# Start-up reordering: value-weight centring, the routing rank matmuls, and token scatters split into smaller batches across the first three steps

A Trainium2 kernel in raw Bass, reviewed for correctness before it was run.

## The reference

~~~python
import numpy as np
import jax
import jax.numpy as jnp
def _softmax(x, axis=-1):
    return jax.nn.softmax(x, axis=axis)
def _gelu(x):
    return jax.nn.gelu(x, approximate=True)
def _silu(x):
    return jax.nn.silu(x)
def _sigmoid(x):
    return jax.nn.sigmoid(x)
def _layernorm(x, axis=-1, eps=1e-05):
    m = jnp.mean(x, axis=axis, keepdims=True)
    v = jnp.var(x, axis=axis, keepdims=True)
    return (x - m) / jnp.sqrt(v + eps)
def _scatter_add(tgt, idx, src, axis=0):
    return tgt.at[idx].add(src)
def _segment_sum(src, seg, n):
    return jax.ops.segment_sum(src, seg, n)
kernel_name = 'mk_prb_d1_jaxref_r8_1e1753'
def setup_inputs(seed: int=0):
    np.random.seed(seed)
    _w = jnp.asarray
    def _L0_attn_setup():
        import jax, jax.numpy as jnp
        import numpy as np
        L, D, F, H = (4, 128, 256, 8)
        DH = D // H
        EPS = 1e-05
        def _layer_norm(x, scale, bias):
            mu = x.mean(-1, keepdims=True)
            var = x.var(-1, keepdims=True)
            return (x - mu) * jax.lax.rsqrt(var + EPS) * scale + bias
        def _rotate(x, cos, sin):
            x1, x2 = (x[..., 0::2], x[..., 1::2])
            r1 = x1 * cos - x2 * sin
            r2 = x1 * sin + x2 * cos
            return jnp.stack([r1, r2], axis=-1).reshape(x.shape)
        def _decay_matrix(S):
            gammas = 1.0 - jnp.exp(jnp.linspace(np.log(1 / 32), np.log(1 / 64), H)).astype(jnp.float32)
            n = jnp.arange(S)
            diff = (n[:, None] - n[None, :]).astype(jnp.float32)
            pw = jnp.exp(jnp.clip(diff, 0.0)[None] * jnp.log(gammas)[:, None, None])
            return jnp.where(diff[None] >= 0, pw, 0.0)
        def _retention(x, Wq, Wk, Wv, Wg, Wo, gn_s, gn_b, Dm, cos, sin):
            B, S, _ = x.shape
            Q = (x @ Wq).reshape(B, S, H, DH)
            K = (x @ Wk).reshape(B, S, H, DH)
            V = (x @ Wv).reshape(B, S, H, DH)
            Q = _rotate(Q, cos, sin)
            K = _rotate(K, cos, -sin)
            att = jnp.einsum('bnhd,bmhd->bhnm', Q, K) * Dm
            Y = jnp.einsum('bhnm,bmhd->bnhd', att, V)
            mu = Y.mean(-1, keepdims=True)
            var = Y.var(-1, keepdims=True)
            Y = (Y - mu) * jax.lax.rsqrt(var + EPS)
            Y = Y.reshape(B, S, D) * gn_s + gn_b
            G = jax.nn.swish(x @ Wg)
            return G * Y @ Wo
        key = jax.random.key(seed)
        ks = jax.random.split(key, 8)
        B, S = (4, 128)
        sd = 1.0 / np.sqrt(D)
        sf = 1.0 / np.sqrt(F)
        return {'X': jax.random.normal(ks[0], (B, S, D), jnp.float32), 'Wq': jax.random.normal(ks[1], (L, D, D), jnp.float32) * sd, 'Wk': jax.random.normal(ks[2], (L, D, D), jnp.float32) * sd, 'Wv': jax.random.normal(ks[3], (L, D, D), jnp.float32) * sd, 'Wg': jax.random.normal(ks[4], (L, D, D), jnp.float32) * sd, 'Wo': jax.random.normal(ks[5], (L, D, D), jnp.float32) * sd, 'W1': jax.random.normal(ks[6], (L, D, F), jnp.float32) * sd, 'W2': jax.random.normal(ks[7], (L, F, D), jnp.float32) * sf, 'ln_scale': jnp.ones((D,), jnp.float32), 'ln_bias': jnp.zeros((D,), jnp.float32), 'gn_scale': jnp.ones((L, D), jnp.float32), 'gn_bias': jnp.zeros((L, D), jnp.float32)}
    _L0_attn_in = _L0_attn_setup()
    def _L0_ffn_setup():
        import jax, jax.numpy as jnp
        import numpy as np
        CAPACITY_FACTOR = 1.25
        key = jax.random.key(seed)
        k1, k2, k3, k4 = jax.random.split(key, 4)
        B, T, D, F, E = (4, 512, 128, 512, 8)
        s = 0.02
        return {'x': jax.random.normal(k1, (B, T, D), dtype=jnp.float32), 'wg': jax.random.normal(k2, (D, E), dtype=jnp.float32) * s, 'W1': jax.random.normal(k3, (E, D, F), dtype=jnp.float32) * s, 'b1': jnp.zeros((E, F), dtype=jnp.float32), 'W2': jax.random.normal(k4, (E, F, D), dtype=jnp.float32) * s, 'b2': jnp.zeros((E, D), dtype=jnp.float32)}
    _L0_ffn_in = _L0_ffn_setup()
    _d = {'L0_attn_X': _L0_attn_in['X'], 'L0_attn_Wq': _L0_attn_in['Wq'], 'L0_attn_Wk': _L0_attn_in['Wk'], 'L0_attn_Wv': _L0_attn_in['Wv'], 'L0_attn_Wg': _L0_attn_in['Wg'], 'L0_attn_Wo': _L0_attn_in['Wo'], 'L0_attn_W1': _L0_attn_in['W1'], 'L0_attn_W2': _L0_attn_in['W2'], 'L0_attn_ln_scale': _L0_attn_in['ln_scale'], 'L0_attn_ln_bias': _L0_attn_in['ln_bias'], 'L0_attn_gn_scale': _L0_attn_in['gn_scale'], 'L0_attn_gn_bias': _L0_attn_in['gn_bias'], 'L0_ffn_wg': _L0_ffn_in['wg'], 'L0_ffn_W1': _L0_ffn_in['W1'], 'L0_ffn_b1': _L0_ffn_in['b1'], 'L0_ffn_W2': _L0_ffn_in['W2'], 'L0_ffn_b2': _L0_ffn_in['b2']}
    _x0 = _d['L0_attn_X']
    _d['L0_attn_X'] = jax.random.normal(jax.random.fold_in(jax.random.key(seed), 1), (2, 2048, 128), dtype=_x0.dtype)
    del _x0
    return _d
def reference(L0_attn_X, L0_attn_Wq, L0_attn_Wk, L0_attn_Wv, L0_attn_Wg, L0_attn_Wo, L0_attn_W1, L0_attn_W2, L0_attn_ln_scale, L0_attn_ln_bias, L0_attn_gn_scale, L0_attn_gn_bias, L0_ffn_wg, L0_ffn_W1, L0_ffn_b1, L0_ffn_W2, L0_ffn_b2):
    def _L0_attn_ref(X, Wq, Wk, Wv, Wg, Wo, W1, W2, ln_scale, ln_bias, gn_scale, gn_bias):
        import jax, jax.numpy as jnp
        import numpy as np
        L, D, F, H = (4, 128, 256, 8)
        DH = D // H
        EPS = 1e-05
        def _layer_norm(x, scale, bias):
            mu = x.mean(-1, keepdims=True)
            var = x.var(-1, keepdims=True)
            return (x - mu) * jax.lax.rsqrt(var + EPS) * scale + bias
        def _rotate(x, cos, sin):
            x1, x2 = (x[..., 0::2], x[..., 1::2])
            r1 = x1 * cos - x2 * sin
            r2 = x1 * sin + x2 * cos
            return jnp.stack([r1, r2], axis=-1).reshape(x.shape)
        def _decay_matrix(S):
            gammas = 1.0 - jnp.exp(jnp.linspace(np.log(1 / 32), np.log(1 / 64), H)).astype(jnp.float32)
            n = jnp.arange(S)
            diff = (n[:, None] - n[None, :]).astype(jnp.float32)
            pw = jnp.exp(jnp.clip(diff, 0.0)[None] * jnp.log(gammas)[:, None, None])
            return jnp.where(diff[None] >= 0, pw, 0.0)
        def _retention(x, Wq, Wk, Wv, Wg, Wo, gn_s, gn_b, Dm, cos, sin):
            B, S, _ = x.shape
            Q = (x @ Wq).reshape(B, S, H, DH)
            K = (x @ Wk).reshape(B, S, H, DH)
            V = (x @ Wv).reshape(B, S, H, DH)
            Q = _rotate(Q, cos, sin)
            K = _rotate(K, cos, -sin)
            att = jnp.einsum('bnhd,bmhd->bhnm', Q, K) * Dm
            Y = jnp.einsum('bhnm,bmhd->bnhd', att, V)
            mu = Y.mean(-1, keepdims=True)
            var = Y.var(-1, keepdims=True)
            Y = (Y - mu) * jax.lax.rsqrt(var + EPS)
            Y = Y.reshape(B, S, D) * gn_s + gn_b
            G = jax.nn.swish(x @ Wg)
            return G * Y @ Wo
        B, S, _ = X.shape
        pos = jnp.arange(S, dtype=jnp.float32)
        inv_freq = 1.0 / 10000.0 ** (jnp.arange(0, DH, 2, dtype=jnp.float32) / DH)
        ang = pos[:, None] * inv_freq[None, :]
        cos = jnp.cos(ang)[None, :, None, :]
        sin = jnp.sin(ang)[None, :, None, :]
        Dm = _decay_matrix(S)
        for i in range(L):
            Yr = _retention(_layer_norm(X, ln_scale, ln_bias), Wq[i], Wk[i], Wv[i], Wg[i], Wo[i], gn_scale[i], gn_bias[i], Dm, cos, sin) + X
            X = jax.nn.gelu(_layer_norm(Yr, ln_scale, ln_bias) @ W1[i]) @ W2[i] + Yr
        return X
    def _L0_ffn_ref(x, wg, W1, b1, W2, b2):
        import jax, jax.numpy as jnp
        import numpy as np
        CAPACITY_FACTOR = 1.25
        B, T, D = x.shape
        E = wg.shape[1]
        N = B * T
        capacity = int(N / E * CAPACITY_FACTOR) + 1
        xf = x.reshape(N, D)
        logits = xf @ wg
        scores = jax.nn.softmax(logits, axis=-1)
        top1 = jnp.argmax(scores, axis=-1)
        combine_w = jnp.take_along_axis(scores, top1[:, None], axis=1)[:, 0]
        oh = jax.nn.one_hot(top1, E, dtype=jnp.int32)
        rank = jnp.take_along_axis(jnp.cumsum(oh, axis=0), top1[:, None], axis=1)[:, 0] - 1
        valid = rank < capacity
        trash = E * capacity
        slot = jnp.where(valid, top1 * capacity + rank, trash)
        buf = jnp.zeros((E * capacity + 1, D), dtype=x.dtype).at[slot].set(xf)
        eb = buf[:E * capacity].reshape(E, capacity, D)
        h = jax.nn.gelu(jnp.einsum('ecd,edf->ecf', eb, W1) + b1[:, None, :], approximate=False)
        y = jnp.einsum('ecf,efd->ecd', h, W2) + b2[:, None, :]
        yf = y.reshape(E * capacity, D)
        gathered = yf[jnp.minimum(slot, E * capacity - 1)]
        out_flat = jnp.where(valid[:, None], gathered, 0.0) * combine_w[:, None]
        return out_flat.reshape(B, T, D)
    x = L0_attn_X
    xn = _layernorm(x, axis=-1)
    x = x + _L0_attn_ref(xn, L0_attn_Wq, L0_attn_Wk, L0_attn_Wv, L0_attn_Wg, L0_attn_Wo, L0_attn_W1, L0_attn_W2, L0_attn_ln_scale, L0_attn_ln_bias, L0_attn_gn_scale, L0_attn_gn_bias) + _L0_ffn_ref(xn, L0_ffn_wg, L0_ffn_W1, L0_ffn_b1, L0_ffn_W2, L0_ffn_b2)
    return x
_drawn_inputs = setup_inputs
def setup_inputs(seed=0):
    import zlib
    import numpy as np
    out = dict(_drawn_inputs(seed))
    spreads = {'L0_attn_ln_scale': (1.0, 0.2),
     'L0_attn_ln_bias': (0.0, 0.1),
     'L0_attn_gn_scale': (1.0, 0.2),
     'L0_attn_gn_bias': (0.0, 0.1),
     'L0_ffn_b1': (0.0, 0.8),
     'L0_ffn_b2': (0.0, 0.8)}
    factors = {'L0_ffn_wg': 8.0, 'L0_ffn_W1': 8.0, 'L0_ffn_W2': 8.0}
    for name, (base, spread) in spreads.items():
        noise = np.random.default_rng([zlib.crc32(name.encode()), seed]).standard_normal(out[name].shape)
        drawn = base * np.exp(spread * noise) if base else spread * noise
        out[name] = jnp.asarray(drawn.astype(out[name].dtype))
    for name, factor in factors.items():
        out[name] = (out[name] * factor).astype(out[name].dtype)
    return out
~~~

## The kernel before

This version passed the check below.

Parts that the change does not touch are left out, as marked.

~~~python
from contextlib import ExitStack
import numpy as np
import concourse.bass as bass
from concourse import mybir
from concourse.alu_op_type import AluOpType as ALU
F32 = mybir.dt.float32
I32 = mybir.dt.int32
U32 = mybir.dt.uint32
ACT = mybir.ActivationFunctionType
AX = mybir.AxisListType
P = 128
GC = 4
GT = GC * P
HP = P // 2
EPS = 1e-5
IDENT = 0
TRI = IDENT + P
CAUSAL = TRI + P
ONES = CAUSAL + HP
BLOCKDEC = ONES + P
HEADMASK = BLOCKDEC + P
BLOCKMEAN = HEADMASK + 4
DECAY = BLOCKMEAN + 8
KEEP = DECAY + 1
DECKEEP = KEEP + 4
REVEXP = DECKEEP + 4
NOTFIRST = REVEXP + 8
CONSTS = NOTFIRST + 8 * 32
def shape_constants(S, H, DH):
    D = H * DH
# ... lines 31 to 55 left out
    c[:, CAUSAL:CAUSAL + HP] = np.tile(np.triu(np.ones((HP, HP))), (2, 1))
# ... lines 57 to 67 left out
    c[:, NOTFIRST:] = np.tile(np.arange(32) > 0, 8)
    return c, rope_c, rope_s
def retention_moe(nc, x, wqkv, wg, wo, w1, w2, ln, gn, gate, ew1, eb1, ew2, eb2,
                  consts, rope_c, rope_s, out):
    NTOK, D = x.shape
    NCH = NTOK // P
    NG = NCH // GC
    SCH = rope_c.shape[1]
    L = wo.shape[1]
    H, DH = 8, 16
    E, _, FE = ew1.shape
    FB = FE // P
    CAP = int(NTOK / E * 1.25) + 1
    FULL = CAP // P
    TAIL = CAP - FULL * P
    assert D == P and TAIL == 1 and FULL == 5 and NG == 8 and L == 4
    STEPS = L * NG
    FIRST, LAST = 2, STEPS - 3
    UNROLL = 4
    assert (LAST - FIRST + 1) % UNROLL == 0
    PARAMS = 16 * 8
    FIRST_GROUPS = ((0, 1, 2), (3, 4, 5), (6, 7))
    with ExitStack() as ctx:
        def sb(name, shape, dt=F32):
            return ctx.enter_context(nc.sbuf_tensor(name, shape, dt))
        def sem(name):
            return ctx.enter_context(nc.semaphore(name))
        def sems(name, n):
            return [sem(f"{name}{i}") for i in range(n)]
        bank = [ctx.enter_context(nc.psum_tensor(f"bank{i}", [P, 512], F32)) for i in range(8)]
        cst = sb("cst", [P, CONSTS])
        ident, tri, ones = (cst[:, o:o + P] for o in (IDENT, TRI, ONES))
        causal = cst[:, CAUSAL:CAUSAL + HP]
        blockdec = cst[:, BLOCKDEC:BLOCKDEC + P]
        blockmean = cst[:, BLOCKMEAN:BLOCKMEAN + H]
        xin = sb("xin", [P, NCH, D])
        res = sb("res", [P, NCH, D])
        ropec = sb("ropec", [P, SCH, 2 * D])
        ropes = sb("ropes", [P, SCH, 2 * D])
# ... lines 107 to 167 left out
        e_xT = [e_room[:, 21 * 256 + CAP * k:21 * 256 + CAP * (k + 1)] for k in range(2)]
        routed = room(0, NCH - (LAST + 1 - FIRST), D)
        gt = {n: room(8 + i, 256) for i, n in enumerate(
            ("logit", "shifted", "exp", "equal", "score", "onehot", "scan", "rank"))}
        g_prod = room(16, 256)
        xnT = [room(17 + 2 * k, GT) for k in range(2)]
        lT = [room(21 + 2 * k, GT)[0:E, :] for k in range(2)]
        slot_x = nc.dram_tensor("slot_x", [E * CAP, D], F32, kind="Internal").ap()
        slot_y = nc.dram_tensor("slot_y", [E * CAP, D], F32, kind="Internal").ap()
        x_dram = x.rearrange("(c p) d -> p c d", p=P)
        out_dram = out.rearrange("(c p) d -> p c d", p=P)
        d_const, d_gate, d_params, d_zero = (sem(n) for n in ("d_const", "d_gate", "d_params", "d_zero"))
        d_rope = sems("d_rope", 2)
        d_scatter, d_gather, d_gather_last = sems("d_scatter", len(FIRST_GROUPS)), sem("d_gather"), sem("d_gather_last")
        d_x = sems("d_x", 4)
        d_ew, d_ex, d_ey = sems("d_ew", 2), sems("d_ex", 2), sems("d_ey", 2)
        d_out = sem("d_out")
        zeroed, cleared, v_centred, prepared, ln0_var, ln0_rstd, ln0_done = (
            sem(n) for n in ("zeroed", "cleared", "v_centred", "prepared", "ln0_var", "ln0_rstd", "ln0_done"))
        g_xT_psum, g_xT_ready, g_lT_psum, g_lT_ready, g_logits, g_shifted, g_exp, g_onehot, g_ranks, g_slots, \
            chained = (sem(n) for n in ("g_xT_psum", "g_xT_ready", "g_lT_psum", "g_lT_ready", "g_logits",
                                        "g_shifted", "g_exp", "g_onehot", "g_ranks", "g_slots", "chained"))
        e_rows_psum, e_xT_ready, e_y_psum, e_y_ready = (
            sems(n, 2) for n in ("e_rows_psum", "e_xT_ready", "e_y_psum", "e_y_ready"))
        e_ha_psum, e_hb_psum, e_ha_ready, e_hb_ready = (
            sems(n, FB) for n in ("e_ha_psum", "e_hb_psum", "e_ha_ready", "e_hb_ready"))
        t1_psum, t2_psum, var_psum, g_psum, vt_psum, w1a_psum, w1b_psum, rt_psum, w2_psum, wo_psum, \
            tq_psum, tk_psum, y_psum = (sem(n + "_psum") for n in (
                "t1", "t2", "var", "g", "vt", "w1a", "w1b", "rt", "w2", "wo", "tq", "tk", "y"))
        xhat_ready, xT_ready, x2hat_ready, x2T_ready, var8_ready, gate_ready, vare_ready, rstd_ready, \
# ... lines 198 to 209 left out
        USES = [
# ... lines 211 to 214 left out
        PLACE = {name: i for i, (name, _, _) in enumerate(USES)}
# ... lines 216 to 287 left out
        def _(sp):
            sp.dma_start(cst[:], consts).then_inc(d_const, 16)
            for k in range(4):
                sp.dma_start(xin[:, cols(k, 8), :], x_dram[:, cols(k, 8), :]).then_inc(d_x[k], 16)
            sp.wait_ge(zeroed, 1)
            slot_rows = slot_x.rearrange("r d -> (r d)").rearrange("(p k) -> p k", p=P)
            for k in range(E * CAP * D // P // CAP):
                sp.dma_start(slot_rows[:, cols(k, CAP)], zeros[:, :]).then_inc(d_zero, 16)
            def load_weights(e, par):
                a = ew1[bass.ds(e, 1)] if not isinstance(e, int) else ew1[e:e + 1]
                b = ew2[bass.ds(e, 1)] if not isinstance(e, int) else ew2[e:e + 1]
                sp.dma_start(e_w1[par], a.rearrange("a p f -> (a p) f")).then_inc(d_ew[par], 16)
                sp.dma_start(e_w2[par], b.rearrange("a (f p) d -> p (a f) d", p=P)).then_inc(d_ew[par], 16)
            def load_bias(e, par):
                d = eb2[bass.ds(e, 1)] if not isinstance(e, int) else eb2[e:e + 1]
                sp.dma_start(e_b2[par], d.rearrange("a d -> (a d)").partition_broadcast(P)).then_inc(d_ew[par], 16)
            slot_tiles = slot_x.rearrange("(e r) d -> e r d", e=E)
            def load_rows(e, par):
                src = slot_tiles[e:e + 1] if isinstance(e, int) else slot_tiles[bass.ds(e, 1)]
                sp.dma_start(e_x[par][:, 0:FULL, :], src[:, 0:FULL * P, :].rearrange(
                    "a (i p) d -> p (a i) d", p=P)).then_inc(d_ex[par], 16)
                sp.dma_start(e_x[par][0:1, FULL, :], src[:, FULL * P:CAP, :].rearrange(
                    "a r d -> (a r) d")).then_inc(d_ex[par], 16)
            load_weights(0, 0)
            load_weights(1, 1)
            for k, groups in enumerate(FIRST_GROUPS):
                sp.wait_ge(d_scatter[k], len(groups) * 16 * GC)
            for e in range(2):
                load_rows(e, e)
                load_bias(e, e)
            with sp.Fori(0, (E - 2) // 2) as i:
                for k in range(2):
                    e = i * 2 + k
                    sp.wait_ge(e_rows_psum[1], e + 1)
                    load_rows(e + 2, k)
                    sp.wait_ge(e_y_ready[1], e + 1)
                    load_weights(e + 2, k)
                    load_bias(e + 2, k)
            for g in range(NG):
                if g < NG - GC:
                    sp.wait_ge(out_ready, g + 1)
                else:
                    sp.wait_ge(ffn_added, STEPS - NG + g + 1)
                sp.dma_start(out_dram[:, cols(g, GC), :], xin[:, cols(g, GC), :]).then_inc(d_out, 16)
            sp.wait_ge(d_out, 16 * NG)
        @block.tensor
        def _(pe):
            def transpose(dst, src, last=None):
                mm = pe.transpose(dst, src, ident[0:src.shape[0], 0:src.shape[0]])
                if last is not None:
                    mm.then_inc(last, 1)
            def mm(dst, lhsT, rhs, start=True, stop=True):
                return pe.matmul(dst, lhsT, rhs, start=start, stop=stop)
            pe.wait_ge(d_const, 16)
            for i in range(NG + 2):
                g = i
                if g < NG:
                    if g % 2 == 0:
                        pe.wait_ge(ln0_done, g // 2 + 1)
                    if g >= 2:
                        pe.wait_ge(g_xT_ready, g - 1)
                    for j in range(GC):
                        transpose(bank[g % 2][:, cols(j)], res[:, GC * g + j, :], g_xT_psum if j == GC - 1 else None)
                g = i - 1
                if 0 <= g < NG:
# ... lines 353 to 355 left out
                    if g >= 2:
                        pe.wait_ge(g_lT_ready, g - 1)
                    mm(bank[2 + g % 2][0:E, :], gw_sb[:, :], xnT[g % 2]).then_inc(g_lT_psum, 1)
                g = i - 2
                if g >= 0:
                    pe.wait_ge(g_lT_ready, g + 1)
                    for j in range(GC):
                        c = GC * g + j
                        transpose(bank[4][:, cols(c, E)], lT[g % 2][:, cols(j)], g_logits if c == NCH - 1 else None)
            pe.wait_ge(g_onehot, 1)
            mm(bank[0][:, 0:256], tri, gt["onehot"])
            mm(bank[1][:, 0:256], ones, gt["onehot"]).then_inc(g_ranks, 1)
            def expert(e, par, n):
                def rows(x, parity, k):
                    pe.wait_ge(d_ex[parity], k)
                    for i in range(GC):
                        transpose(bank[0][:, cols(i)], x[:, i, :], e_rows_psum[0] if i == GC - 1 else None)
                    transpose(bank[1][:, 0:P], x[:, GC, :])
                    mm(bank[1][:, P:P + 1], x[0:1, FULL, :], ones[0:1, 0:1]).then_inc(e_rows_psum[1], 1)
                first = isinstance(e, int) and e == 0
                final = isinstance(e, int) and e == E - 1
                half = (e >> 1) if not isinstance(e, int) else e // 2
                if first:
                    rows(e_x[0], 0, 32)
                pe.wait_ge(d_ew[par], (half + 1) * 48)
                for f in range(FB):
# ... lines 382 to 384 left out
                    need(pe, e_ha_ready[(f + 2) % FB], n(0) if f >= 2 else n(-1))
                    mm(bank[2 + f % 2][:, :], w, e_xT[par][:, 0:GT]).then_inc(e_ha_psum[f], 1)
                    if f == 0:
                        pe.wait_ge(e_xT_ready[1], n(0))
                    need(pe, e_hb_ready[(f + 2) % FB], n(0) if f >= 2 else n(-1))
                    mm(bank[4 + f % 2][:, 0:CAP - GT], w, e_xT[par][:, GT:CAP]).then_inc(e_hb_psum[f], 1)
                if not final:
                    rows(e_x[1 - par], 1 - par, (((e + 1) >> 1) + 1) * 32)
# ... lines 393 to 418 left out
            def project(t, n, j):
                need(pe, qkv_read[(j + 3) % GC], n(1) if j else n(0))
                if isinstance(t, int) and t == -1 and j == 0:
                    pe.wait_ge(v_centred, 1)
                mm(bank[2][:, 0:3 * P], xT[:, cols(j)], row(wqkv_all, layer_of(t + 1))).then_inc(qkv_psum[j], 1)
            halves = [slice(0, HP), slice(HP, P)]
            def scores(t, par, n, j):
                need_alone(pe, probs_ready[(j + 3) % GC], n(0) if j else n(-1))
                if j == 0:
                    if isinstance(t, int) and t == 0:
                        pe.wait_ge(g_slots, 1)
                    for s in (kT_ready, qa_ready, qb_ready):
                        need_alone(pe, s, n(0))
# ... lines 432 to 439 left out
            def values(par, n, j):
# ... lines 441 to 443 left out
                for a in range(2):
                    pe.matmul(bank[4 - a][:, cols(j, HP)], smask[:, (2 * j + a) % 4, :],
                              qT[:, par, 4, P * j + HP * a:P * j + HP * a + HP],
                              start=True, stop=False, skip_group_check=True)
                need_alone(pe, probs_ready[j], n(0))
                for h in range(H):
                    r = 32 * (h // 2)
                    for a in range(2):
                        last = pe.matmul(bank[4 - a][r:r + 32, cols(j, HP)], vpad[halves[a], par, j, cols(h, 32)],
                                         probs[halves[a], j % 2, h // 4, cols(h % 4, HP)], start=False,
                                         stop=h % 2 == 1, tile_position=(HP * a, r), skip_group_check=True)
                last.then_inc(av_done[j], 1)
            def transposes(name, src, done, width=P):
                for j in range(GC):
                    transpose(ring_bank(name)[:, cols(j, width)], src(j), done if j == GC - 1 else None)
            def step(t, par, n):
                s1, s2, s3, s4 = stages(t)
                if s1:
                    free("t1", t, n)
                    pe.wait_ge(xhat_ready, n(1))
                    transposes("t1", lambda j: xhat[:, j, :], t1_psum)
                if s2:
                    scores(t, par, n, 0)
                if s3:
                    free("var", t, n)
                    pe.wait_ge(y_ready, n(-1))
                    mm(ring_bank("var")[0:H, :], blockmean, ysq[:, :]).then_inc(var_psum, 1)
                if s1:
                    if isinstance(t, int) and t == -1:
                        pe.wait_ge(d_params, PARAMS)
                    pe.wait_ge(xT_ready, n(1))
                    project(t, n, 0)
                    free("g", t, n)
                    pe.wait_ge(wg_ready, n(1))
                    mm(ring_bank("g")[:, :], wg_now[:, :], xT[:, :]).then_inc(g_psum, 1)
                if s3:
                    free("vt", t, n)
                    need_alone(pe, var8_ready, n(-1))
                    transposes("vt", lambda j: var8[:, cols(j)], vt_psum, H)
                if s2:
                    scores(t, par, n, 1)
                    values(par, n, 0)
                if s1:
                    project(t, n, 1)
                if s4:
# ... lines 489 to 494 left out
                if s4:
                    free("w1a", t, n)
                    pe.wait_ge(x2T_ready, n(-2))
                    pe.wait_ge(w1_ready, n(-2))
                    mm(ring_bank("w1a")[:, :], w1_now[:, 0:P], x2T[:, :]).then_inc(w1a_psum, 1)
                if s1:
                    project(t, n, 2)
                if s2:
                    scores(t, par, n, 3)
                if s4:
                    free("w1b", t, n)
                    mm(ring_bank("w1b")[:, :], w1_now[:, P:2 * P], x2T[:, :]).then_inc(w1b_psum, 1)
                if s1:
                    project(t, n, 3)
# ... lines 509 to 540 left out
        def _(act):
            act.dma_start(gw_sb[:, :], gate).then_inc(d_gate, 16)
            for dst, src in ((wqkv_all, wqkv), (wg_all, wg), (ln_sb, ln), (b1_sb, eb1), (gn_sb, gn), (wo_all, wo),
                             (w1_all, w1), (w2_all, w2)):
                act.dma_start(dst[:], src).then_inc(d_params, 16)
            for k in range(2):
                rows = cols(k, SCH // 2)
# ... lines 548 to 556 left out
            act.wait_ge(g_shifted, 1)
            act.activation(gt["exp"], gt["shifted"], ACT.Exp).then_inc(g_exp, 1)
            def expert(e, par, n):
                for f in range(FB):
# ... lines 561 to 577 left out
            def as_row(ap):
                return ap.unsqueeze(1)
            act.wait_ge(d_params, PARAMS)
            act.copy(wg_now[:, :], wg_all[:, 0, :]).then_inc(wg_ready, 1)
            def step(t, par, n):
# ... lines 583 to 596 left out
                if s3:
                    act.wait_ge(rstd_ready, n(-1))
                    act.copy(rstdx[:, :].rearrange("p (h d) -> p h d", d=DH),
                             rstd[:, :].unsqueeze(2).to_broadcast([P, GC * H, DH])).then_inc(rstdx_ready, 1)
                if s4:
                    act.wait_ge(w1b_psum, n(-2))
# ... lines 603 to 629 left out
        def _(dve):
            links = [0]
            def link(ins):
                links[0] += 1
                ins.then_inc(chained, 1)
                dve.wait_ge(chained, links[0])
            def tt(out, a, b, op):
                return nc.vector.tensor_tensor(out, a, b, op)
            for k in range(4):
# ... lines 639 to 644 left out
                link(last)
                nc.vector.tensor_scalar(ve0[:, cols(k, 8)], mv0[:, cols(k, 8), 1], EPS, None, ALU.add).then_inc(ln0_var, 1)
            for k in range(4):
                dve.wait_ge(ln0_rstd, k + 1)
                for c in range(8 * k, 8 * k + 8):
                    last = nc.vector.tensor_scalar(res[:, c, :], xin[:, c, :], mv0[:, c, 0:1], rs0[:, c:c + 1],
                                                   ALU.subtract, ALU.mult)
                last.then_inc(ln0_done, 1)
            def ln_apply(i, mv, rs, dst, done):
                x = group_rows(res, i)
                for j in range(GC):
                    last = nc.vector.tensor_scalar(dst[:, j, :], x[:, j, :], mv[:, j, 0:1], rs[:, j:j + 1],
                                                   ALU.subtract, ALU.mult)
                last.then_inc(done, 1)
            ln1 = (stats[:, 0:GC], mv1, ve1, ln1_st, ln1_mv, ln1_var)
            ln2 = (stats[:, GC:2 * GC], mv2, ve2, ln2_st, ln2_mv, ln2_var)
            def ln_stats(i, which, value):
# ... lines 662 to 667 left out
                for j in range(GC):
                    last = nc.vector.bn_aggr(mv[:, j, :], st[:, j, :])
                last.then_inc(mean_done, 1)
                dve.wait_ge(mean_done, value)
                nc.vector.tensor_scalar(ve[:, :], mv[:, :, 1], EPS, None, ALU.add).then_inc(var_done, 1)
            dve.wait_ge(ln0_done, 4)
            ln_stats(0, ln1, 1)
            dve.wait_ge(ln1_rstd, 1)
            ln_apply(0, mv1, rs1, xhat, xhat_ready)
            def by_chunk(ap):
                return ap.rearrange("p (c e) -> p c e", e=E)
            def by_expert(ap):
                return ap.rearrange("p (e c) -> p c e", e=E)
            def over_e(ap):
                return ap.unsqueeze(2).to_broadcast([P, NCH, E])
            revexp = cst[:, REVEXP:REVEXP + E].unsqueeze(1).to_broadcast([P, NCH, E])
            dve.wait_ge(g_logits, 1)
            link(nc.vector.tensor_copy(gt["logit"], bank[4][:, 0:256]))
            link(nc.vector.tensor_reduce(gsm["max"][:, :], by_chunk(gt["logit"]), AX.X, ALU.max))
            tt(by_chunk(gt["shifted"]), by_chunk(gt["logit"]), over_e(gsm["max"][:, :]), ALU.subtract).then_inc(g_shifted, 1)
            link(tt(by_chunk(gt["equal"]), by_chunk(gt["logit"]), over_e(gsm["max"][:, :]), ALU.is_equal))
            link(tt(by_chunk(gt["score"]), by_chunk(gt["equal"]), revexp, ALU.mult))
            link(nc.vector.tensor_reduce(gsm["rev"][:, :], by_chunk(gt["score"]), AX.X, ALU.max))
            tt(by_expert(gt["onehot"]), revexp, over_e(gsm["rev"][:, :]), ALU.is_equal).then_inc(g_onehot, 1)
            dve.wait_ge(g_exp, 1)
            link(nc.vector.tensor_reduce(gsm["sum"][:, :], by_chunk(gt["exp"]), AX.X, ALU.add))
            link(nc.vector.reciprocal(gsm["inv"][:, :], gsm["sum"][:, :]))
            dve.wait_ge(g_ranks, 1)
            link(nc.vector.tensor_tensor_scan(gt["scan"], cst[:, NOTFIRST:NOTFIRST + 256], bank[1][:, 0:256], 0.0,
                                              ALU.mult, ALU.add))
            link(tt(gt["scan"], gt["scan"], bank[1][:, 0:256], ALU.subtract))
            link(tt(gt["rank"], gt["scan"], bank[0][:, 0:256], ALU.add))
            link(tt(g_prod, gt["rank"], gt["onehot"], ALU.mult))
            link(nc.vector.tensor_reduce(gsm["rank"][:, :], by_expert(g_prod), AX.X, ALU.add))
            link(nc.vector.tensor_scalar(gsm["kept"][:, :], gsm["rank"][:, :], float(CAP), None, ALU.is_le))
            tt(weight[:, :], gsm["inv"][:, :], gsm["kept"][:, :], ALU.mult)
            nc.vector.tensor_scalar(gsm["far"][:, :], gsm["kept"][:, :], -1e6, 1e6, ALU.mult, ALU.add)
            link(nc.vector.scalar_tensor_tensor(out=gsm["slot"][:, :], in0=gsm["rev"][:, :], scalar=-float(CAP),
                                                in1=gsm["rank"][:, :], op0=ALU.mult, op1=ALU.add))
            nc.vector.scalar_tensor_tensor(out=slots[:, :], in0=gsm["slot"][:, :], scalar=float(E * CAP - 1),
                                           in1=gsm["far"][:, :], op0=ALU.add, op1=ALU.add).then_inc(g_slots, 1)
            dve.wait_ge(d_params, PARAMS)
            wv = wqkv_all[:, :, 2 * P:3 * P].rearrange("p l (h d) -> p l h d", d=DH)
            mean = vare[:, :].rearrange("p (l h) -> p l h", l=L)
            link(nc.vector.tensor_reduce(mean, wv, AX.X, ALU.add))
            link(nc.vector.tensor_scalar(mean, mean, -1.0 / DH, None, ALU.mult))
            for l in range(L):
                last = tt(wv[:, l], wv[:, l], mean[:, l, :].unsqueeze(2).to_broadcast([P, H, DH]), ALU.add)
            last.then_inc(v_centred, 1)
            nc.vector.memset(slot_now[:, :], 0).then_inc(merged, 1)
            nc.vector.memset(flat(state), 0.0).then_inc(prepared, 1)
            dve.wait_ge(prepared, 1)
            def expert(e, par, n):
                half = (e >> 1) if not isinstance(e, int) else e // 2
                def take(parity, k):
                    dve.wait_ge(e_rows_psum[0], k)
                    nc.vector.tensor_copy(e_xT[parity][:, 0:GT], bank[0][:, :]).then_inc(e_xT_ready[0], 1)
                    dve.wait_ge(e_rows_psum[1], k)
                    nc.vector.tensor_copy(e_xT[parity][:, GT:CAP], bank[1][:, 0:CAP - GT]).then_inc(e_xT_ready[1], 1)
                if isinstance(e, int) and e == 0:
                    take(0, 1)
                if not (isinstance(e, int) and e == E - 1):
                    take(1 - par, n(1))
                dve.wait_ge(d_ew[par], (half + 1) * 48)
                dve.wait_ge(d_ey[par], half * 32) if not isinstance(half, int) or half > 0 else None
                dve.wait_ge(e_y_psum[0], n(0))
                tt(e_y[par][:, 0:GC, :], bank[6][:, :].rearrange("p (i d) -> p i d", d=D),
                   e_b2[par].unsqueeze(1).to_broadcast([P, GC, D]), ALU.add).then_inc(e_y_ready[0], 1)
                dve.wait_ge(e_y_psum[1], n(0))
                tt(e_y[par][:, GC, :], bank[7][:, 0:P], e_b2[par], ALU.add)
                tt(e_y[par][0:1, FULL, :], bank[7][0:1, P:2 * P], e_b2[par][0:1, :], ALU.add).then_inc(e_y_ready[1], 1)
            def experts():
                run_experts(dve, expert)
# ... lines 741 to 764 left out
            def rotate(t, par, n, j):
# ... lines 766 to 777 left out
                tt(pairs(rs_[:, j % 2:j % 2 + 1, :]), pairs(src)[:, :, ::-1, :],
                   pairs(chunk_row(ropes, t + 1, j)), ALU.mult).then_inc(qkv_read[j], 1)
            def merge(c, rows):
                nc.vector.scalar_tensor_tensor(out=row(xin, c), in0=rows, scalar=row(weight, c), in1=row(xin, c),
                                               op0=ALU.mult, op1=ALU.add).then_inc(merged, 1)
            def plus_res(g):
                dve.wait_ge(merged, 1 + GC * (g + 1))
                x = xin[:, cols(g, GC), :]
                return tt(x, x, res[:, cols(g, GC), :], ALU.add)
            def step(t, par, n):
# ... lines 788 to 793 left out
                if s3:
                    dve.wait_ge(vt_psum, n(-1))
                    nc.vector.tensor_scalar(vare[:, :], ring_bank("vt")[:, 0:GC * H], EPS, None,
                                            ALU.add).then_inc(vare_ready, 1)
                if s4:
                    dve.wait_ge(ln2_rstd, n(-2))
# ... lines 800 to 818 left out
                if s3:
                    dve.wait_ge(rt_psum, n(-1))
                    l = layer_of(t - 1)
                    nc.vector.scalar_tensor_tensor(out=ysb[:, :], in0=ring_bank("rt")[:, :], scalar=row(gn_sb, l),
                                                   in1=ysb[:, :], op0=ALU.mult, op1=ALU.mult).then_inc(z1_ready, 1)
                    dve.wait_ge(z1_ready, n(-1))
                    i = (t - 1) % 4 if isinstance(t, int) else (t - 1) & 3
                    nc.vector.scalar_tensor_tensor(out=zT[:, :].unsqueeze(1), in0=ysb[:, :].unsqueeze(1),
                                                   scalar=row(gn_sb, l + L), in1=row(gateT, i), op0=ALU.add,
                                                   op1=ALU.mult).then_inc(zT_ready, 1)
                if s4:
                    x = group_rows(res, t - 2)
# ... lines 831 to 834 left out
                    dve.wait_ge(w2_psum, n(-2))
                    tt(x, x, ring_bank("w2")[:, :].rearrange("p (j d) -> p j d", d=D), ALU.add).then_inc(ffn_added, 1)
                if s1:
                    dve.wait_ge(q_ready, n(1))
                    for v in range(2, 4):
                        last = nc.vector.tensor_scalar(qT[:, 1 - par, v, :], qT[:, 1 - par, 4, :],
                                                       cst[:, HEADMASK + v:HEADMASK + v + 1], None, ALU.mult)
                    last.then_inc(qb_ready, 1)
                if not isinstance(t, int):
                    need_alone(dve, d_gather, t * 16 - 16 * (FIRST - 1))
                    merge(t - FIRST, rows_now[:, :, :])
                if isinstance(t, int) and t == LAST + 2:
                    dve.wait_ge(d_gather_last, 16 * routed.shape[1])
                    for c in range(LAST + 1 - FIRST, NCH):
                        merge(c, row(routed, c - (LAST + 1 - FIRST)))
                if s3:
                    if isinstance(t, int) and t == 1:
                        dve.wait_ge(d_scatter[0], 16 * GC * len(FIRST_GROUPS[0]))
                    dve.wait_ge(wo_psum, n(-1))
                    x = group_rows(res, t - 1)
                    tt(x, x, ring_bank("wo")[:, :].rearrange("p (j d) -> p j d", d=D), ALU.add).then_inc(attn_added, 1)
                    need_alone(dve, attn_added, n(-1))
                    ln_stats(t - 1, ln2, n(-1))
                if isinstance(t, int) and LAST < t <= LAST + 2:
                    for g in range(2 * (t - LAST - 1), 2 * (t - LAST)):
                        plus_res(g).then_inc(out_ready, 1)
            run_steps(dve, step, experts)
        @block.gpsimd
        def _(pool):
            nc.gpsimd.memset(zeros, 0.0).then_inc(zeroed, 1)
            nc.gpsimd.memset(power[:, :], -0.5).then_inc(cleared, 1)
            nc.gpsimd.memset(vpad[:].rearrange("p a b c -> p (a b c)"), 0.0).then_inc(cleared, 1)
            pool.wait_ge(cleared, 2)
            def reciprocal_root(out, v):
                return nc.gpsimd.tensor_tensor(out, v, power[:, 0:v.shape[1]], ALU.pow)
            for k in range(4):
                pool.wait_ge(ln0_var, k + 1)
                reciprocal_root(rs0[:, cols(k, 8)], ve0[:, cols(k, 8)]).then_inc(ln0_rstd, 1)
            pool.wait_ge(ln1_var, 1)
            reciprocal_root(rs1[:, :], ve1[:, :]).then_inc(ln1_rstd, 1)
            def scatter(g, done):
                for c in range(GC * g, GC * g + GC):
                    nc.gpsimd.indirect_dma_start(
                        out=slot_x, out_offset=bass.IndirectOffsetOnAxis(ap=slots[:, c:c + 1], axis=0),
                        in_=res[:, c, :], in_offset=None, bounds_check=E * CAP - 1,
                        oob_is_err=False).then_inc(done, 16)
            def gather(rows, offsets, done):
                nc.gpsimd.indirect_dma_start(
                    out=rows, out_offset=None, in_=slot_y,
                    in_offset=bass.IndirectOffsetOnAxis(ap=offsets, axis=0),
                    bounds_check=E * CAP - 1, oob_is_err=False).then_inc(done, 16)
            slot_tiles = slot_y.rearrange("(e r) d -> e r d", e=E)
            def expert(e, par, n):
                dst = slot_tiles[e:e + 1] if isinstance(e, int) else slot_tiles[bass.ds(e, 1)]
                pool.wait_ge(e_y_ready[1], n(0))
                pool.dma_start(dst[:, 0:FULL * P, :].rearrange("a (i p) d -> p (a i) d", p=P),
                               e_y[par][:, 0:FULL, :]).then_inc(d_ey[par], 16)
                pool.dma_start(dst[:, FULL * P:CAP, :].rearrange("a r d -> (a r) d"),
                               e_y[par][0:1, FULL, :]).then_inc(d_ey[par], 16)
            def experts():
                run_experts(pool, expert)
                for k in range(2):
                    pool.wait_ge(d_ey[k], 32 * (E // 2))
            def rotated(par, n, j):
                pool.wait_ge(qkv_read[j], n(1))
                nc.gpsimd.tensor_tensor(qk[:, 1 - par, j, :], rc[:, j % 2, :], rs_[:, j % 2, :], ALU.add).then_inc(qk_ready[j], 1)
            def step(t, par, n):
                s1, s2, s3, s4 = stages(t)
                if s1:
                    rotated(par, n, 0)
                if s3:
                    pool.wait_ge(vare_ready, n(-1))
                    reciprocal_root(rstd[:, :], vare[:, :]).then_inc(rstd_ready, 1)
                mine = FIRST_GROUPS[t + 1] if isinstance(t, int) and t + 1 < len(FIRST_GROUPS) else ()
                if mine:
                    if t == -1:
                        pool.wait_ge(g_slots, 1)
                        pool.wait_ge(ln0_done, 4)
                        pool.wait_ge(d_zero, 16 * (E * D // P))
                    for g in mine[:-1]:
                        scatter(g, d_scatter[t + 1])
                if s1:
                    rotated(par, n, 1)
                if not isinstance(t, int) or t + 2 < STEPS:
                    pool.wait_ge(ln1_var, n(2))
                    reciprocal_root(rs1[:, :], ve1[:, :]).then_inc(ln1_rstd, 1)
                if s1:
                    rotated(par, n, 2)
                if not isinstance(t, int):
                    need_alone(pool, merged, t + (1 - FIRST))
                    nc.gpsimd.memset(rows_now[:, 0, :], 0.0).then_inc(slot_ready, 1)
                    nc.gpsimd.tensor_copy(slot_now[:, :], row(slots, t - FIRST)).then_inc(slot_ready, 1)
                    need_alone(pool, slot_ready, t * 2 - 2 * (FIRST - 1))
                    gather(rows_now[:, 0, :], slot_now[:, :], d_gather)
                if isinstance(t, int) and t == LAST + 1:
                    nc.gpsimd.memset(flat(routed), 0.0).then_inc(cleared, 1)
                    pool.wait_ge(cleared, 3)
                    for k in range(routed.shape[1]):
                        gather(routed[:, k, :], slots[:, LAST + 1 - FIRST + k:LAST + 2 - FIRST + k], d_gather_last)
                if mine:
                    scatter(mine[-1], d_scatter[t + 1])
                if s1:
                    rotated(par, n, 3)
                if s3:
                    pool.wait_ge(ln2_var, n(-1))
                    reciprocal_root(rs2[:, :], ve2[:, :]).then_inc(ln2_rstd, 1)
            run_steps(pool, step, experts)
def kernel(**inputs):
    import concourse.bacc as _bacc
    from concourse.bass_utils import run_bass_kernel_spmd as _run
    a = {k: np.asarray(v) for k, v in inputs.items()}
    B, S, D = a["L0_attn_X"].shape
    H, DH = 8, 16
    order = np.arange(D).reshape(H, DH // 2, 2).transpose(0, 2, 1).reshape(D)
    qkv = [a["L0_attn_Wq"][:, :, order], a["L0_attn_Wk"][:, :, order], a["L0_attn_Wv"]]
    L, F = a["L0_attn_W1"].shape[0], a["L0_attn_W1"].shape[2]
    consts, rope_c, rope_s = shape_constants(S, H, DH)
    arrays = {
        "x": a["L0_attn_X"].reshape(B * S, D),
# ... lines 954 to 971 left out
    args = [nc.dram_tensor(k, v.shape, mybir.dt.from_np(v.dtype), kind="ExternalInput").ap() for k, v in arrays.items()]
    args.append(nc.dram_tensor("out_0", (B * S, D), F32, kind="ExternalOutput").ap())
# ... lines 974 to 977 left out
~~~

## The change

The change shortens the start-up of the retention and mixture-of-experts kernel. The vector engine centres the value weights before the routing arithmetic, so the first projection no longer waits for routing to finish. The rank matmuls move into step -1 behind the first projection and the gate matmul, which gives TensorE work while the one-hot matrix is still being built. The 32 scatter DMAs are dealt out as 11, 11 and 10 over steps -1, 0 and 1, in four small batches between the rotary additions, so they delay the Pool engine's other work less.

~~~diff
--- before.py
+++ after.py
@@ -85,9 +85,10 @@
     FIRST, LAST = 2, STEPS - 3
     UNROLL = 4
     assert (LAST - FIRST + 1) % UNROLL == 0
     PARAMS = 16 * 8
-    FIRST_GROUPS = ((0, 1, 2), (3, 4, 5), (6, 7))
+    SCATTERS = [[range(n, min(n + k, NCH)) for n, k in ((11 * t, 3), (11 * t + 3, 3), (11 * t + 6, 2), (11 * t + 8, 3))]
+                for t in range(3)]
     with ExitStack() as ctx:
         def sb(name, shape, dt=F32):
             return ctx.enter_context(nc.sbuf_tensor(name, shape, dt))
         def sem(name):
@@ -177,9 +178,9 @@
         x_dram = x.rearrange("(c p) d -> p c d", p=P)
         out_dram = out.rearrange("(c p) d -> p c d", p=P)
         d_const, d_gate, d_params, d_zero = (sem(n) for n in ("d_const", "d_gate", "d_params", "d_zero"))
         d_rope = sems("d_rope", 2)
-        d_scatter, d_gather, d_gather_last = sems("d_scatter", len(FIRST_GROUPS)), sem("d_gather"), sem("d_gather_last")
+        d_scatter, d_gather, d_gather_last = sems("d_scatter", len(SCATTERS)), sem("d_gather"), sem("d_gather_last")
         d_x = sems("d_x", 4)
         d_ew, d_ex, d_ey = sems("d_ew", 2), sems("d_ex", 2), sems("d_ey", 2)
         d_out = sem("d_out")
         zeroed, cleared, v_centred, prepared, ln0_var, ln0_rstd, ln0_done = (
@@ -309,10 +310,10 @@
                 sp.dma_start(e_x[par][0:1, FULL, :], src[:, FULL * P:CAP, :].rearrange(
                     "a r d -> (a r) d")).then_inc(d_ex[par], 16)
             load_weights(0, 0)
             load_weights(1, 1)
-            for k, groups in enumerate(FIRST_GROUPS):
-                sp.wait_ge(d_scatter[k], len(groups) * 16 * GC)
+            for k, places in enumerate(SCATTERS):
+                sp.wait_ge(d_scatter[k], 16 * sum(map(len, places)))
             for e in range(2):
                 load_rows(e, e)
                 load_bias(e, e)
             with sp.Fori(0, (E - 2) // 2) as i:
@@ -361,11 +362,8 @@
                     pe.wait_ge(g_lT_ready, g + 1)
                     for j in range(GC):
                         c = GC * g + j
                         transpose(bank[4][:, cols(c, E)], lT[g % 2][:, cols(j)], g_logits if c == NCH - 1 else None)
-            pe.wait_ge(g_onehot, 1)
-            mm(bank[0][:, 0:256], tri, gt["onehot"])
-            mm(bank[1][:, 0:256], ones, gt["onehot"]).then_inc(g_ranks, 1)
             def expert(e, par, n):
                 def rows(x, parity, k):
                     pe.wait_ge(d_ex[parity], k)
                     for i in range(GC):
@@ -452,8 +450,12 @@
                         last = pe.matmul(bank[4 - a][r:r + 32, cols(j, HP)], vpad[halves[a], par, j, cols(h, 32)],
                                          probs[halves[a], j % 2, h // 4, cols(h % 4, HP)], start=False,
                                          stop=h % 2 == 1, tile_position=(HP * a, r), skip_group_check=True)
                 last.then_inc(av_done[j], 1)
+            def ranks():
+                pe.wait_ge(g_onehot, 1)
+                mm(bank[0][:, 0:256], tri, gt["onehot"])
+                mm(bank[1][:, 0:256], ones, gt["onehot"]).then_inc(g_ranks, 1)
             def transposes(name, src, done, width=P):
                 for j in range(GC):
                     transpose(ring_bank(name)[:, cols(j, width)], src(j), done if j == GC - 1 else None)
             def step(t, par, n):
@@ -475,8 +477,10 @@
                     project(t, n, 0)
                     free("g", t, n)
                     pe.wait_ge(wg_ready, n(1))
                     mm(ring_bank("g")[:, :], wg_now[:, :], xT[:, :]).then_inc(g_psum, 1)
+                    if isinstance(t, int) and t == -1:
+                        ranks()
                 if s3:
                     free("vt", t, n)
                     need_alone(pe, var8_ready, n(-1))
                     transposes("vt", lambda j: var8[:, cols(j)], vt_psum, H)
@@ -673,8 +677,16 @@
             dve.wait_ge(ln0_done, 4)
             ln_stats(0, ln1, 1)
             dve.wait_ge(ln1_rstd, 1)
             ln_apply(0, mv1, rs1, xhat, xhat_ready)
+            dve.wait_ge(d_params, PARAMS)
+            wv = wqkv_all[:, :, 2 * P:3 * P].rearrange("p l (h d) -> p l h d", d=DH)
+            mean = vare[:, :].rearrange("p (l h) -> p l h", l=L)
+            link(nc.vector.tensor_reduce(mean, wv, AX.X, ALU.add))
+            link(nc.vector.tensor_scalar(mean, mean, -1.0 / DH, None, ALU.mult))
+            for l in range(L):
+                last = tt(wv[:, l], wv[:, l], mean[:, l, :].unsqueeze(2).to_broadcast([P, H, DH]), ALU.add)
+            last.then_inc(v_centred, 1)
             def by_chunk(ap):
                 return ap.rearrange("p (c e) -> p c e", e=E)
             def by_expert(ap):
                 return ap.rearrange("p (e c) -> p c e", e=E)
@@ -705,16 +717,8 @@
             link(nc.vector.scalar_tensor_tensor(out=gsm["slot"][:, :], in0=gsm["rev"][:, :], scalar=-float(CAP),
                                                 in1=gsm["rank"][:, :], op0=ALU.mult, op1=ALU.add))
             nc.vector.scalar_tensor_tensor(out=slots[:, :], in0=gsm["slot"][:, :], scalar=float(E * CAP - 1),
                                            in1=gsm["far"][:, :], op0=ALU.add, op1=ALU.add).then_inc(g_slots, 1)
-            dve.wait_ge(d_params, PARAMS)
-            wv = wqkv_all[:, :, 2 * P:3 * P].rearrange("p l (h d) -> p l h d", d=DH)
-            mean = vare[:, :].rearrange("p (l h) -> p l h", l=L)
-            link(nc.vector.tensor_reduce(mean, wv, AX.X, ALU.add))
-            link(nc.vector.tensor_scalar(mean, mean, -1.0 / DH, None, ALU.mult))
-            for l in range(L):
-                last = tt(wv[:, l], wv[:, l], mean[:, l, :].unsqueeze(2).to_broadcast([P, H, DH]), ALU.add)
-            last.then_inc(v_centred, 1)
             nc.vector.memset(slot_now[:, :], 0).then_inc(merged, 1)
             nc.vector.memset(flat(state), 0.0).then_inc(prepared, 1)
             dve.wait_ge(prepared, 1)
             def expert(e, par, n):
@@ -848,9 +852,9 @@
                     for c in range(LAST + 1 - FIRST, NCH):
                         merge(c, row(routed, c - (LAST + 1 - FIRST)))
                 if s3:
                     if isinstance(t, int) and t == 1:
-                        dve.wait_ge(d_scatter[0], 16 * GC * len(FIRST_GROUPS[0]))
+                        dve.wait_ge(d_scatter[0], 16 * sum(map(len, SCATTERS[0])))
                     dve.wait_ge(wo_psum, n(-1))
                     x = group_rows(res, t - 1)
                     tt(x, x, ring_bank("wo")[:, :].rearrange("p (j d) -> p j d", d=D), ALU.add).then_inc(attn_added, 1)
                     need_alone(dve, attn_added, n(-1))
@@ -871,14 +875,20 @@
                 pool.wait_ge(ln0_var, k + 1)
                 reciprocal_root(rs0[:, cols(k, 8)], ve0[:, cols(k, 8)]).then_inc(ln0_rstd, 1)
             pool.wait_ge(ln1_var, 1)
             reciprocal_root(rs1[:, :], ve1[:, :]).then_inc(ln1_rstd, 1)
-            def scatter(g, done):
-                for c in range(GC * g, GC * g + GC):
+            def scatter(t, place):
+                if not isinstance(t, int) or t + 1 >= len(SCATTERS):
+                    return
+                if t == -1 and place == 0:
+                    pool.wait_ge(g_slots, 1)
+                    pool.wait_ge(ln0_done, 4)
+                    pool.wait_ge(d_zero, 16 * (E * D // P))
+                for c in SCATTERS[t + 1][place]:
                     nc.gpsimd.indirect_dma_start(
                         out=slot_x, out_offset=bass.IndirectOffsetOnAxis(ap=slots[:, c:c + 1], axis=0),
                         in_=res[:, c, :], in_offset=None, bounds_check=E * CAP - 1,
-                        oob_is_err=False).then_inc(done, 16)
+                        oob_is_err=False).then_inc(d_scatter[t + 1], 16)
             def gather(rows, offsets, done):
                 nc.gpsimd.indirect_dma_start(
                     out=rows, out_offset=None, in_=slot_y,
                     in_offset=bass.IndirectOffsetOnAxis(ap=offsets, axis=0),
@@ -904,18 +914,12 @@
                     rotated(par, n, 0)
                 if s3:
                     pool.wait_ge(vare_ready, n(-1))
                     reciprocal_root(rstd[:, :], vare[:, :]).then_inc(rstd_ready, 1)
-                mine = FIRST_GROUPS[t + 1] if isinstance(t, int) and t + 1 < len(FIRST_GROUPS) else ()
-                if mine:
-                    if t == -1:
-                        pool.wait_ge(g_slots, 1)
-                        pool.wait_ge(ln0_done, 4)
-                        pool.wait_ge(d_zero, 16 * (E * D // P))
-                    for g in mine[:-1]:
-                        scatter(g, d_scatter[t + 1])
+                scatter(t, 0)
                 if s1:
                     rotated(par, n, 1)
+                scatter(t, 1)
                 if not isinstance(t, int) or t + 2 < STEPS:
                     pool.wait_ge(ln1_var, n(2))
                     reciprocal_root(rs1[:, :], ve1[:, :]).then_inc(ln1_rstd, 1)
                 if s1:
@@ -930,12 +934,12 @@
                     nc.gpsimd.memset(flat(routed), 0.0).then_inc(cleared, 1)
                     pool.wait_ge(cleared, 3)
                     for k in range(routed.shape[1]):
                         gather(routed[:, k, :], slots[:, LAST + 1 - FIRST + k:LAST + 2 - FIRST + k], d_gather_last)
-                if mine:
-                    scatter(mine[-1], d_scatter[t + 1])
+                scatter(t, 2)
                 if s1:
                     rotated(par, n, 3)
+                scatter(t, 3)
                 if s3:
                     pool.wait_ge(ln2_var, n(-1))
                     reciprocal_root(rs2[:, :], ve2[:, :]).then_inc(ln2_rstd, 1)
             run_steps(pool, step, experts)
~~~

## The check

The check is the build for the chip, then a run in the instruction-level simulator with its race detector on. The run must end, and the outputs must be finite and agree with the reference within bounds. The ways it can end:

A. it passes
B. a data race: two accesses to the same memory (SBUF, PSUM or DRAM) that nothing orders, a PSUM bank conflict among them
C. a semaphore race: a wait that different increments can meet, or an increment or clear that is not ordered with a wait and can change what the wait sees
D. deadlock or hang: instructions wait on each other for ever, whether the build finds the cycle, the simulator stops, or the run times out
E. NaN or inf turns up in an output or on the way
F. wrong values: finite, but they differ from the reference by more than the check allows
G. a read of memory that was never written or still holds another tile's data, or an access out of bounds
H. the build refuses the kernel: no space, an operand or instruction that the hardware rules do not allow, or a check of the builder such as low-precision accumulation
I. the chip stops the program with an error

## The review, before the run

**Wait cycle through the moved rank matmuls (highest risk).** VectorE now stops at `dve.wait_ge(g_ranks, 1)` until TensorE has run most of the front of step -1. That front needs the following:
- `xhat_ready` ≥ 1 comes from `ln_apply(0, ...)`, which precedes the routing block.
- `v_centred` ≥ 1 is now also produced ahead of the routing block. Had it stayed behind `g_slots`, `project(-1, n, 0)` would wait for VectorE while VectorE waited for `g_ranks`. Moving both together is required, and both were moved.
- `d_params` ≥ 128 is met by eight DMAs that ScalarE issues at its start with no wait before them.
- `wg_ready` comes from ScalarE after its Exp. That Exp needs only `g_shifted`, which VectorE raises before the `g_ranks` wait.
- `qkv_read[3]` is waited at `n(0)`, which is 0 at t = -1.
- `xT_ready` has its producer in left-out lines. If ScalarE copies xT, the chain is logits, `g_shifted`, Exp, xT, project, g, `g_onehot`, ranks, with no cycle. If VectorE's own `step` copied it, the kernel would hang.

The VectorE lines left out at the head of `step` are few, and rotation 0 belongs there. The ScalarE head has room for the t1, var and g evacuations before `rstdx`. ScalarE is the likelier owner. This place deserves the least trust.

**PSUM banks.** The Trainium skill's PSUM page says engines collide per bank and quadrant, so each early write needs a check.
- `ranks()` writes banks 0 and 1. Their earlier transposes were evacuated before the logit loop could finish.
- The next writer after the ranks is apparently `scores`. It still has `pe.wait_ge(g_slots, 1)` at t = 0, which follows VectorE's reads of both banks.
- `project(-1, n, 0)` writes bank 2. Its last routing contents were read before `g_lT_ready` reached 8, which TensorE waited for.
- VectorE may still be reading logits from bank 4 while t1 is written. With scores on 0/1, projection on 2 and `values` on `bank[4 - a]`, the ring is left with 5 to 7. `values` at t = 0 follows the `g_slots` wait.
- Project 1 onward needs `qkv_read[0]` from VectorE's step -1, after routing. Only t1, project 0 and g really run earlier.

**Centring.** The sums in `vare` are chained by `link` before they are read. `vare` is next written in stage 3 at t = 1, on the same engine, behind the later `link` waits of the routing block. After the centring, `wqkv_all` is read only by `project`, behind `v_centred`. The `chained` counter is counted in program order, so moving the block keeps it consistent.

**Scatter coverage.** Batches start at 11t, 11t+3, 11t+6 and 11t+8 with sizes 3, 3, 2, 3. The first two steps cover chunks 0–10 and 11–21. The third covers 22–24, 25–27, 28–29 and `range(30, min(33, 32))`, that is 30–31. All 32 chunks appear once.

**Scatter counts.** Increments are 176, 176 and 160, and SP waits for `16 * sum(map(len, places))`, the same totals. Each wait is for the full total, so no partial DMA completion can satisfy it.

**In-place updates of `res`.** The first update is group 0 (chunks 0–3) at t = 1. VectorE first waits for `d_scatter[0]` ≥ 176, which covers chunks 0–10. Later groups are updated from t = 2, after the expert phase. That phase follows SP's wait on all three scatter semaphores through `d_ex` and `e_rows_psum`.

**Pool order.** The first batch still waits for `g_slots`, `ln0_done` and all eight zeroing DMAs (128). Later batches follow in program order. `scatter` returns for loop registers and for t ≥ 2. VectorE's t = 1 wait needs only Pool's step -1 batches, so it adds no cycle.

**Expert room reuse.** TensorE's read of `gt["onehot"]` precedes `g_ranks`, then `g_slots`, then the scatters, then `load_rows`. The two early `load_weights` calls were already unordered with routing before the change.

**Numerics and build.** Operands, shapes and instruction forms are the same as before. No shown use of `FIRST_GROUPS` remains, and `SCATTERS` is a plain Python list built from `NCH`.

Chances: A 82%, B 5%, C 1%, D 8%, E 0.5%, F 1.5%, G 1%, H 0.7%, I 0.3%.

Forecast: A

## The result

The version passed the check.

## Why

The run passed, and the version before it passed the same check. The explanation is that each moved block kept the order its readers need, and that the new counts are taken from the list that drives the DMAs.

**The rank matmuls and the centring.** In code order, VectorE now runs `ln_apply(0, ...)`, the centring with `last.then_inc(v_centred, 1)`, the routing up to the one-hot, and then `dve.wait_ge(g_ranks, 1)`. In step -1, TensorE runs the t1 transposes, `project(t, n, 0)`, the g matmul and then `ranks()`.

TensorE therefore waits for `v_centred` before it can raise `g_ranks`, and VectorE raises `v_centred` before it waits for `g_ranks`. With only `ranks()` moved and the centring left after `g_slots`, TensorE would stop at `pe.wait_ge(v_centred, 1)` and VectorE at `g_ranks`, for ever.

The other waits ahead of `ranks()` in the printed lines of step -1 are `xhat_ready`, `xT_ready`, `d_params`, `qkv_read[3]` at `n(0)`, `wg_ready` and the two ring `free` calls. `rotate` on VectorE raises `qkv_read`, so a run that ended shows that `n(0)` is already met at t = -1. The producers of `xhat_ready`, `d_params` and `wg_ready` are in printed lines. `wg_ready` follows ScalarE's Exp, which needs `g_shifted`, and VectorE raises that before the `g_ranks` wait. The producer of `xT_ready` is in left-out lines. VectorE cannot enter its `step` before `g_ranks`, so a run that ended shows that `xT_ready` does not come from there.

**Banks 0 and 1.** `ranks()` writes them, and VectorE reads them in the scan, the subtraction and the addition, all before `g_slots`. At t = 0, `scores` waits at `pe.wait_ge(g_slots, 1)`, which follows them. That wait does not stand alone: `project` for j = 1 already needs `qkv_read[0]`, and `scores` needs `qb_ready`, and VectorE raises both in its own steps, after the routing. The banks that `scores` and the ring use are in left-out lines; the race detector accepted them.

**Bank 2.** The first projection can now start during routing. The earlier logit results in that bank have been read, because the last logit transposes stand behind `pe.wait_ge(g_lT_ready, g + 1)` with g = 7.

**Scatter counts.** The batches take chunks 0–10, 11–21 and 22–31, the last cut by `min(n + k, NCH)`. That gives 11, 11 and 10 DMAs, so the semaphores reach 176, 176 and 160. SP waits for `16 * sum(map(len, places))`, the same numbers.

Had VectorE's wait at t = 1 kept the old 16 · 4 · 3 = 192, it would never have been met. Had a place been one chunk short, the waits would have shrunk with the list, and that chunk's tokens would have gone through the experts as rows never scattered: a wrong value rather than a hang.

**In-place updates of `res`.** At t = 1 only group 0, chunks 0–3, is updated, behind `dve.wait_ge(d_scatter[0], ...)`, which covers chunks 0–10. Group 2 holds chunks 8–11, and chunk 11 now belongs to `d_scatter[1]`. Its protection is the expert phase, whose token rows SP loads only after all three scatter waits. That this phase stands between t = 1 and t = 2 is inferred from `merge(t - FIRST, ...)`, since `run_steps` is left out.

**Not settled.** No run with one part of the change left out is shown, so the hangs and the lost chunk described above are reasoned from code and not run. No timing is shown either.

## On a chip

The code waits for the full total on every scatter semaphore, and the Trainium skill's page "DMA: Bandwidth & Descriptors" says that only the full count means the data has landed, so the new batching adds no dependence on partial counts. A run on a chip is not shown, and neither is whether the reordering shortens the start-up there.

## The review in hindsight

The forecast was right. The deciding step was to put the two moves side by side: "Had it stayed behind `g_slots`, `project(-1, n, 0)` would wait for VectorE while VectorE waited for `g_ranks`." It then went through most of the other waits ahead of `ranks()` one by one, and worked out the scatter totals 176, 176 and 160 against both waiters.

The producer of `xT_ready` stayed open, because it is in left-out lines. The review said so, named it as the least trusted place and gave the hang 8%. The pass rules out the case it feared.

One small gap is real. Both `free("t1", t, n)` and `free("g", t, n)` also stand ahead of `ranks()`, and the review's list of waits does not name them. A `free` that needed a reader in VectorE's `step` would have closed the same cycle. The body of `free` is left out, so this could have been listed as a suspicion but not closed by reading.

## What to carry to other kernels

When work moves later on one engine, list every wait that now stands ahead of it, and check that none of them depends, directly or through another engine, on something that the engine waiting for its result does only after that wait. Such a move can mean that a producer on the other engine must move too, as the centring did here.

When DMAs are dealt out anew, check the ranges for full coverage separately from the waits. A wait computed from the same list follows the list's mistakes, and any reader that relied on the old grouping needs its own check.
